# A change to a kernel

A Trainium2 kernel in Tile. Each change is traced through the code before it is run; then its result is given, and at the end why.

## The inputs

From the reference program:

~~~python
kernel_name = 'mk_sandwich_d1_jaxref_r8_cf1b76'
~~~

The reference program's inputs, by name, type and shape:

~~~text
L0_attn_x: float32 [16, 256, 256]
L0_attn_W_Q: float32 [16, 256, 128]
L0_attn_W_K: float32 [16, 256, 128]
L0_attn_W_V: float32 [16, 256, 128]
L0_attn_W_O: float32 [16, 128, 256]
L0_attn_b_Q: float32 [16, 128]
L0_attn_b_K: float32 [16, 128]
L0_attn_b_V: float32 [16, 128]
L0_attn_b_O: float32 [256]
L0_ffn_gate_W_packed: int32 [2048, 128]
L0_ffn_gate_scales: float32 [2048, 8]
L0_ffn_up_W_packed: int32 [2048, 128]
L0_ffn_up_scales: float32 [2048, 8]
L0_ffn_down_W_packed: int32 [256, 1024]
L0_ffn_down_scales: float32 [256, 64]
~~~

## The kernel

This version passes the check below. Parts that the changes do not touch are left out, as marked.

~~~python
import math
from collections import deque
from contextlib import ExitStack
import concourse.bass as bass
import concourse.tile as tile
from concourse import mybir
from concourse._compat import with_exitstack
from concourse.masks import make_identity
# ... lines 9 to 14 stand in the diff
P = 128
NT = B * S
TB = 512
NBLK = NT // TB
NG = 8
BIG = 1.0e30
EPS = 1e-5
@with_exitstack
def kernel_body(
    ctx: ExitStack,
    tc: tile.TileContext,
    x: bass.AP,
    wq: bass.AP,
    wk: bass.AP,
    wv: bass.AP,
    wo: bass.AP,
# ... lines 31 to 41 left out
):
    nc = tc.nc
    qscale = -1.0 / math.sqrt(E)
    const = ctx.enter_context(tc.tile_pool(name="const", bufs=1))
    wp = ctx.enter_context(tc.tile_pool(name="w", bufs=2))
    work = ctx.enter_context(tc.tile_pool(name="work", bufs=2))
    small = ctx.enter_context(tc.tile_pool(name="small", bufs=3))
    dram = ctx.enter_context(tc.tile_pool(name="dram", bufs=1, space=bass.MemoryType.DRAM))
    ps = ctx.enter_context(tc.tile_pool(name="ps", bufs=1, space=bass.MemoryType.PSUM))
    def f(ap):
        return ap.bitcast(F32)
    ident = const.tile([P, P], F32, name="ident")
    make_identity(nc, ident)
# ... lines 55 to 58 left out
        compare_op=ALU.is_ge, fill=BIG, base=0, channel_multiplier=1,
    )
    mhalf = const.tile([P, 4], F32, name="mhalf")
    nc.gpsimd.memset(mhalf, -0.5)
    bqk = const.tile([P, 3, H], F32, name="bqk")
    bqs = const.tile([P, H], F32, name="bqs")
    boT = const.tile([P, 2], F32, name="boT")
    x1d = dram.tile([NT, D], F32, name="x1d")
    XT = {}
    ready = set()
    queue = [None]
    def dma(dst, src):
        if queue[0] is None:
            queue[0] = nc.sync.dma_start(dst, src).ins
            return
# ... lines 74 to 87 stand in the diff
            ins = op(dst, *args, **kw)
        last[ins.ins.engine] = ins.ins
# ... lines 90 to 110 stand in the diff
        return False
    def add(jobs, job):
        jobs.append([job, 0])
    def overdue(time):
# ... lines 115 to 127 stand in the diff
                if jobs is not splits:
                    for e in range(2):
                        credit[e] -= spent[e] - before[e]
    def finish(jobs):
        while jobs:
            step(jobs, True)
            overdue(now[0] + 2)
    def await_(found, key, jobs):
        while key not in found:
            step(jobs, True)
    def half(t, b, hf):
        r = b * TB + hf * S
        return t[r : r + S, :].rearrange("(t p) d -> p t d", p=P)
    def ln_stats(srcs):
        n = len(srcs)
        st = small.tile([P, 4, 6], F32, tag="st", name="st")
        mv = small.tile([P, 4, 2], F32, tag="mv", name="mv")
        rs = small.tile([P, 4], F32, tag="rs", name="rs")
        for t in range(n):
            run(nc.vector.bn_stats, st[:, t, :], srcs[t])
            if t % 2:
                yield
        for t in range(n):
            run(nc.vector.bn_aggr, mv[:, t, :], st[:, t, :])
        run(nc.vector.tensor_scalar, rs[:, :n], mv[:, :n, 1], EPS, None, ALU.add)
        run(nc.gpsimd.tensor_tensor, rs[:, :n], rs[:, :n], mhalf[:, :n], ALU.pow)
        yield
        return mv, rs
    def pairs_of_h(ap, out):
        return ap.rearrange("p (two h) -> p two h" if out else "p (h two) -> p two h", two=2)
    def ln_apply(dst, src, mv, rs, t):
        spent[1] += D
# ... lines 160 to 171 stand in the diff
        return work.tile([P, 4, D], F32, tag="wide", name=name, bufs=4)
    def spread(hop, tr):
        to = hop.rearrange("(k j) a n -> a j k n", k=4)
        for a in range(4):
            dma(to[a], tr[32 * a : 32 * (a + 1)])
    def turn_tokens(hop, xn):
        tr = wide("xtr").rearrange("p a b -> p (a b)").rearrange("p (k m i) -> p k m i", k=4, m=8)
        for kt in range(2):
            run(
                nc.vector.transpose,
                tr[:, :, 4 * kt : 4 * kt + 4, :].rearrange("p k t i -> p t k i"),
                xn[:, :, kt * P : (kt + 1) * P].rearrange("p t (k j) -> p t k j", k=4),
            )
            yield 1 + kt
        spread(hop, tr.rearrange("p k m i -> p k (m i)"))
        yield -3
    def split_tokens(key, hop):
        xr = wide("xr")
        dma(xr, hop)
        yield -5
        xr = xr.rearrange("p a (m i) -> p m a i", m=8)
        xt = work.tile([P, 2, 2, TB], F32R, tag="xT", name="xT", bufs=4)
        for kt in range(2):
            src = xr[:, 4 * kt : 4 * kt + 4]
            hi, lo = (xt[:, h, kt, :].rearrange("p (t a i) -> p t a i", t=4, a=4) for h in range(2))
            run(nc.scalar.copy, hi, src)
            run(nc.gpsimd.tensor_tensor, lo, src, f(hi), ALU.subtract)
            yield
        XT[key] = xt
        ready.add(key)
    def ln1(b):
        xs = [x_load(x, b, hf) for hf in range(2)]
        yield -4
        mv, rs = yield from ln_stats([xs[hf][:, t, :] for hf in range(2) for t in range(2)])
        xn = wide("xn")
        for t in range(4):
            ln_apply(xn[:, t, :], xs[t // 2][:, t % 2, :], mv, rs, t)
            yield
# ... lines 210 to 245 stand in the diff
    def w_raw(g, n):
        src = {"q": wq, "k": wk, "v": wv, "o": wo}[n]
        raw = work.tile([P, 512], F32, tag="raw", name=f"raw{n}", bufs=6)
        dma(raw, src[g])
        RAW[g, n] = raw
    def w_tile(n):
        return wp.tile([P, 2, 1024 if n == "v" else 512], F32R, tag=f"w{n}", name=f"w{n}", bufs=2)
    def w_view(w):
        return w.rearrange("p s (k c) -> p s k c", k=2)
    HALF = {}
    def w_split(p, n):
        raw = RAW.pop((p, n)).rearrange("p (k c) -> p k c", k=2)
        key, done = p, True
        if n == "v":
            key, done = p // 2, p % 2
            w = HALF.pop(key) if done else w_tile(n)
            if not done:
                HALF[key] = w
            wv_ = w_view(w)[:, :, :, (p % 2) * 256 : (p % 2 + 1) * 256]
        else:
            w = w_tile(n)
            wv_ = w_view(w)
        c = qscale if n == "q" else 1.0
        run(nc.scalar.activation, wv_[:, 0], raw, AF.Copy, scale=c)
        if n in "vo":
            run(nc.gpsimd.tensor_tensor, wv_[:, 1], raw, f(wv_[:, 0]), ALU.subtract)
        else:
            run(nc.vector.scalar_tensor_tensor, wv_[:, 1], raw, c, f(wv_[:, 0]), ALU.mult, ALU.subtract)
        ahead = p + (2 if n == "v" else 1)
        if ahead < NG:
            w_raw(ahead, n)
        if done:
            W[key, n] = w_view(w)
            late.append((now[0] + 2, w_keep, (key, n, w)))
# ... lines 280 to 282 left out
    def split(p, n):
        w_split(p, n)
        yield
# ... lines 286 to 301 left out
    MOVING_LAST = ((0, 0), (1, 0), (0, 1))
    STATIONARY_LAST = ((0, 0), (0, 1), (1, 0))
    def mm3(o, terms, passes=STATIONARY_LAST, start=True, stop=True, shared=False):
        todo = [(lhs(a), rhs(c)) for lhs, rhs in terms for a, c in passes]
        for i, (lhs, rhs) in enumerate(todo):
            run(
                nc.tensor.matmul, o, lhs, rhs, start=start and i == 0, stop=stop and i == len(todo) - 1, skip_group_check=shared
            )
    units = [(b, g, j) for b in range(NBLK) for g in range(NG) for j in range(2)]
    N = len(units)
    pairs = [(b, g) for b in range(NBLK) for g in range(NG)]
    Q, K, V, PR, TR, HOP, PT, PH, Z, PO = {}, {}, {}, {}, {}, {}, {}, {}, {}, {}
    def st_qk(i):
        b, g, j = units[i]
        h = 2 * g + j
        await_(ready, (1, b), urgent)
        await_(W, (i // 2, "k"), splits)
        await_(W, (i // 2, "q"), splits)
        xt = XT[1, b]
        wk_, wq_ = W[i // 2, "k"], W[i // 2, "q"]
        cols = slice(j * E, (j + 1) * E)
        pk = ps.tile([P, TB], F32, tag="pk", name="pk")
        mm3(pk, [(lambda a, kt=kt: wk_[:, a, kt, cols], lambda c, kt=kt: xt[:, c, kt, :]) for kt in range(2)], MOVING_LAST)
        kh = work.tile([P, TB], F32R, tag="kh", name="kh")
        kl = work.tile([P, TB], F32R, tag="kl", name="kl")
        kr = work.tile([P, 2, P], F32, tag="kr", name="kr")
        bias = bqk[:, 1, h : h + 1]
        run(nc.scalar.activation, kh, pk, AF.Identity, bias=bias)
        run(nc.scalar.activation, kr, pk.rearrange("p (a c) -> p a c", a=2)[:, :, 0:P], AF.Identity, bias=bias)
        run(nc.vector.scalar_tensor_tensor, kl, pk, bias, f(kh), ALU.add, ALU.subtract)
        K[i] = (kh, kl, kr)
        pq = ps.tile([P, TB], F32, tag="pq", name="pq")
        mm3(pq, [(lambda a, kt=kt: wq_[:, a, kt, cols], lambda c, kt=kt: xt[:, c, kt, :]) for kt in range(2)], MOVING_LAST)
        qh = work.tile([P, 2, P], F32R, tag="qh", name="qh")
        ql = work.tile([P, 2, P], F32R, tag="ql", name="ql")
        qr = work.tile([P, 2, P], F32, tag="qr", name="qr")
# ... lines 338 to 345 stand in the diff
        await_(W, (w, "v"), splits)
        xt, wt = XT[1, w // (NG // 2)], W[w, "v"]
        pv = ps.tile([P, 4 * E], F32, tag="pv", name="pv")
        tok = slice(bi * S + hf * P, bi * S + hf * P + P)
        mm3(pv, [(lambda a, kt=kt: xt[:, a, kt, tok], lambda c, kt=kt: wt[:, c, kt, :]) for kt in range(2)])
        if hf == 0:
            if bi == 0:
                V[w] = [
# ... lines 354 to 363 stand in the diff
        pr = work.tile([P, 3, 2, P], F32, tag="pr", name="pr")
        mn = small.tile([P, 2, 2], F32, tag="mn", name="mn")
        sm = small.tile([P, 2, 2], F32, tag="sm", name="sm")
        rc = small.tile([P, 2, 2], F32, tag="rc", name="rc")
        parts = ((0, slice(0, 1)), (1, slice(1, 3)))
        scb = []
        for bi in range(2):
            sc = ps.tile([P, 3 * P], F32, tag="sc", name="sc", bufs=2)
            ks = slice(bi * S, (bi + 1) * S)
            run(nc.tensor.matmul, sc[:, 0:P], qr[:, bi, :], kr[:, bi, :], start=True, stop=True)
            mm3(sc[:, P:], [(lambda a: (qh, ql)[a][:, bi, :], lambda c: (kh, kl)[c][:, ks])])
            for q, cs in ((0, slice(0, P)), (1, slice(P, 3 * P))):
                run(
                    nc.vector.tensor_tensor_reduce,
                    sc[:, cs], sc[:, cs], mask[:, 2 * P - (cs.stop - cs.start) :], scale=1.0, scalar=3.0e38,
                    op0=ALU.add, op1=ALU.min, accum_out=mn[:, bi, q : q + 1],
                )
# ... lines 381 to 395 stand in the diff
                    ALU.mult, ALU.mult,
                )
        PR[u] = pr
# ... lines 399 to 410 stand in the diff
        spread(HOP[u], TR.pop(u).rearrange("p k m i -> p k (m i)"))
    def st_b(u):
        pt = work.tile([P, 4, 6, 32], F32, tag="pt", name="pt")
        dma(pt.rearrange("p a m i -> p a (m i)"), HOP.pop(u))
        PT[u] = pt
    def st_p(u):
        pt = PT.pop(u).rearrange("p a m i -> p m a i")
        ph = work.tile([P, 2, 2, P], F32R, tag="ph", name="ph")
# ... lines 419 to 427 stand in the diff
        ph, pl, pd = PH.pop(u)
        vh, vl, vr = V[u // 4]
        e = slice(u % 4 * E, (u % 4 + 1) * E)
        pz = ps.tile([P, TB], F32, tag="pz", name="pz")
        for bi in range(2):
            o = pz[:, bi * S : (bi + 1) * S]
            mm3(o, [(lambda a: (vh, vl)[a][:, bi, e], lambda c: (ph, pl)[c][:, :, bi, :])], MOVING_LAST, stop=False)
            run(nc.tensor.matmul, o[:, P:], vr[:, bi, e], pd[:, bi, :], start=False, stop=True)
# ... lines 436 to 443 stand in the diff
        await_(W, (p, "o"), splits)
        w = W[p, "o"]
        z = [Z[2 * p + j] for j in range(2)]
        if g == 0:
            PO[b, dh] = ps.tile([P, TB], F32, tag=f"po{dh}", name="po")
        po = PO[b, dh]
        cols = slice(dh * P, (dh + 1) * P)
        mm3(
            po, [(lambda a, j=j: w[:, a, j, cols], lambda c, j=j: z[j][c]) for j in range(2)], MOVING_LAST,
            start=g == 0, stop=g == NG - 1, shared=True,
        )
# ... lines 455 to 461 stand in the diff
        return wide("oback").rearrange("p a b -> p (a b)").rearrange("p (a h t j) -> p a h t j", a=4, h=2, t=4)
    def back(tr, dh, src):
        return run(
            nc.vector.transpose, tr[:, :, dh].rearrange("p a t j -> p t a j"),
            src.rearrange("p (t a j) -> p t a j", t=4, a=4),
        )
    def back_load(tr):
        hop = dram.tile([P, 4, 2 * P], F32, tag="ohop", name="ohop", bufs=2)
        spread(hop, tr.rearrange("p a h t j -> p a (h t j)"))
        yield -3
        o = wide("o")
        dma(o, hop)
        yield -5
        o = o.rearrange("p k (h t j) -> p t h k j", h=2, t=4)
        return [o[:, t] for t in range(4)]
    def cols4(ap):
        return ap.rearrange("p (h k j) -> p h k j", h=2, k=4)
    HOP2 = {}
    def mid(b, oT):
        tr = back_tile()
        for dh in range(2):
            back(tr, dh, oT[:, dh])
            yield 1 + dh
        o = yield from back_load(tr)
        xs = [x_load(x, b, hf) for hf in range(2)]
        xt = [xs[t // 2][:, t % 2, :] for t in range(4)]
        mv, rs = yield from ln_stats(o)
        att = wide("att")
        for t in range(4):
            ln_apply(cols4(att[:, t, :]), o[t], mv, rs, t)
            yield
        for hf in range(2):
            run(nc.gpsimd.tensor_tensor, xs[hf], xs[hf], att[:, 2 * hf : 2 * hf + 2, :], ALU.add)
            yield
        mv, rs = yield from ln_stats(xt)
        for hf in range(2):
            dma(half(x1d, b, hf), xs[hf])
        xn = wide("xn")
        for t in range(4):
            ln_apply(pairs_of_h(xn[:, t, :], True), pairs_of_h(xt[t], False), mv, rs, t)
            yield
        HOP2[b] = dram.tile([P, 4, 2 * P], F32, name=f"xhop{b}")
        yield from turn_tokens(HOP2[b], xn)
        ready.add((0, b))
# ... lines 506 to 526 stand in the diff
        if then:
# ... lines 528 to 613 stand in the diff
        nb = ln_shift(mv, rs, 4)
        yield
        fa = wide("fa")
        for t in range(4):
# ... lines 618 to 624 stand in the diff
    def end_now(b, oT, tags):
        fa = wide("fa")
        for hf in range(2):
# ... lines 628 to 668 stand in the diff
        odd = i % 2 == 1
        if p >= 0 and not odd and p < len(pairs):
            b, g = pairs[p]
            if g == 0 and b + 1 < NBLK:
                add(urgent, ln1(b + 1))
            if b == 0 and g == 7:
                pieces = [(fg, n) for fg in range(NG) for n in "gud"]
# ... lines 676 to 683 stand in the diff
            st_o(p - 1, i % 2)
        slot()
        if i + 4 < N:
            st_qk(i + 4)
        if 0 <= i + 3 < N:
            st_t(i + 3)
        if 0 <= i < N:
            st_z(i)
        if i + 4 < N:
            st_v(i + 4)
        if 0 <= i + 2 < N:
            st_b(i + 2)
        if 0 <= i + 3 < N:
            st_w(i + 3)
        for pn, n in ((p + 1, "o"), (p + 5, "v")) if odd else ((p + 3, "k"), (p + 3, "q")):
            if pn > {"o": -1, "v": 2}.get(n, 0):
                w_get(pn, n)
# ... lines 701 to 735 stand in the diff
    import numpy as np
    import concourse.bacc as bacc
    from concourse.bass_utils import run_bass_kernel_spmd
    a = {n.removeprefix("L0_"): np.asarray(v) for n, v in inputs.items()}
    def heads(w):
        return w.reshape(NG, 2, 2, P, E).transpose(0, 3, 2, 1, 4).reshape(NG, P, 512)
    def rows(w):
        return w.reshape(NG, P, 2, P).transpose(0, 3, 2, 1).reshape(NG, P, 256)
    def row_scales(s):
        return s.reshape(NG, P, 2, 8).transpose(0, 3, 2, 1).reshape(NG, 8, 256)
    laid = {
        "x": a["attn_x"].reshape(NT, D),
        "wq": heads(a["attn_W_Q"]),
        "wk": heads(a["attn_W_K"]),
        "wv": heads(a["attn_W_V"]),
        "wo": a["attn_W_O"].reshape(NG, 2, E, D).transpose(0, 2, 1, 3).reshape(NG, P, 512),
# ... lines 752 to 763 left out
    arrays, args = {}, []
    for name, v in laid.items():
        v = np.ascontiguousarray(v)
        arrays[f"in_{name}"] = v
        args.append(nc.dram_tensor(f"in_{name}", v.shape, mybir.dt.from_np(v.dtype), kind="ExternalInput").ap())
    for i, (shape, dtype) in enumerate(_OUTS):
# ... lines 770 to 775 left out
~~~

## The check

Each version is built for the chip and then run in the instruction-level simulator with its race detector on. The run must end, and the outputs must be finite and agree with the reference within bounds. A version can fail by a data race, a semaphore race, a deadlock, NaN or inf, wrong values, a read of memory that it has not written, or a refusal by the build. The simulator fills memory that was never written with NaN and refuses most reads of bytes that still belong to an earlier tile. Tile gives a tile its slot at its first write; tiles of one tag take their slots in the order in which the code first writes them, while other ready work may be reordered; a deadlock over slots is found when the kernel is built. The race detector takes semaphore waits and drains, with what follows from them, as order. Queue order serves between TensorE's matmuls and transposes, except in the row-tile case below; on another engine it does not order a compute instruction's write after an earlier compute instruction's read, whatever the distance. It also counts as data races, when nothing orders them, two engines on one PSUM bank and 32-partition quadrant, reads included; two matmuls from different row tiles of one tiling mode into one bank and quadrant; and two Pool instructions in which different Q7 cores both read or both write the same 16 partitions, the cores being counted from each operand's start partition. A wait on an engine's compute instruction covers its earlier compute instructions. Most reads of SBUF or PSUM bytes last written under another tensor's name are refused, padding included.

## Change 1, to the kernel above

~~~diff
--- before.py
+++ after.py
@@ -9,6 +9,7 @@
 F32 = mybir.dt.float32
 F32R = mybir.dt.float32r
 I32 = mybir.dt.int32
+BF16 = mybir.dt.bfloat16
 AF = mybir.ActivationFunctionType
 ALU = mybir.AluOpType
 B, S, D, H, E, FF = 16, 256, 256, 16, 128, 2048
@@ -74,14 +75,13 @@
         with tc.issue_after(queue[0]):
             queue[0] = nc.sync.dma_start(dst, src).ins
     last = {}
-    strict = [False]
     spent = [0, 0]
     def run(op, dst, *args, **kw):
         if op.__self__ in (nc.vector, nc.gpsimd):
             cols = max(math.prod(ap.shape[1:]) for ap in (dst, args[0]))
+            if op == nc.vector.tensor_scalar:
+                cols //= 2
             spent[op.__self__ is nc.gpsimd] += 100 + cols
-        if not strict[0]:
-            return op(dst, *args, **kw)
         with ExitStack() as behind:
             for m in last.values():
                 behind.enter_context(tc.issue_after(m))
@@ -90,21 +90,14 @@
         return ins
     urgent, behind, splits, idle = deque(), deque(), deque(), deque()
     now = [0]
-    marks = {}
     late = deque()
-    def front(ins):
-        marks[ins.ins.engine] = ins.ins
     def step(jobs, force=False):
         while jobs and (force or jobs[0][1] <= now[0]):
-            with ExitStack() as after:
-                if not strict[0]:
-                    for m in marks.values():
-                        after.enter_context(tc.issue_after(m))
-                try:
-                    wait = next(jobs[0][0]) or 1
-                except StopIteration:
-                    jobs.popleft()
-                    continue
+            try:
+                wait = next(jobs[0][0]) or 1
+            except StopIteration:
+                jobs.popleft()
+                continue
             jobs[0][1] = now[0] + abs(wait)
             if wait > 0:
                 return True
@@ -115,13 +108,13 @@
         while late and late[0][0] <= time:
             _, do, args = late.popleft()
             do(*args)
-    share = [480, 480]
+    share = [480, 560]
     credit = [0, 0]
     def slot():
         now[0] += 1
         overdue(now[0])
         for e in range(2):
-            credit[e] = min(credit[e] + share[e], 2 * share[e])
+            credit[e] = min(credit[e] + share[e], 4 * share[e])
         for jobs in (urgent, splits, behind, idle):
             before = list(spent)
             if (jobs is splits or min(credit) > 0) and step(jobs):
@@ -160,12 +153,15 @@
         run(nc.gpsimd.tensor_scalar, dst, src, mv[:, t, 0:1], rs[:, t : t + 1], ALU.subtract, ALU.mult)
     def ln_shift(mv, rs, n):
         nb = small.tile([P, 4], F32, tag="nb", name="nb")
-        nc.vector.scalar_tensor_tensor(nb[:, :n], mv[:, :n, 0], -1.0, rs[:, :n], ALU.mult, ALU.mult)
+        run(nc.vector.scalar_tensor_tensor, nb[:, :n], mv[:, :n, 0], -1.0, rs[:, :n], ALU.mult, ALU.mult)
         return nb
     def ln_apply_act(dst, src, nb, rs, t):
-        nc.scalar.activation(dst, src, AF.Identity, bias=nb[:, t : t + 1], scale=rs[:, t : t + 1])
-    def x_load(src, b, hf):
-        xs = work.tile([P, 2, D], F32, tag="xs", name="xs", bufs=4)
+        run(nc.scalar.activation, dst, src, AF.Identity, bias=nb[:, t : t + 1], scale=rs[:, t : t + 1])
+    def x_load(src, b, hf, tag=None):
+        if tag:
+            xs = work.tile([P, 3, D], F32, tag=tag, name="xs")[:, 0:2]
+        else:
+            xs = work.tile([P, 2, D], F32, tag="xs", name="xs", bufs=4)
         dma(xs, half(src, b, hf))
         return xs
     def wide(name):
@@ -210,36 +206,38 @@
         hop = dram.tile([P, 4, 2 * P], F32, tag="xhop", name="xhop", bufs=2)
         yield from turn_tokens(hop, xn)
         yield from split_tokens((1, b), hop)
-    def to_xT(b, hf, xn, tag):
-        tp = ps.tile([P, 2, S], F32, tag=tag, name="tpx")
-        for kt in range(2):
-            for t in range(2):
-                nc.tensor.transpose(
-                    tp[:, kt, t * P : (t + 1) * P], xn[:, t, kt * P : (kt + 1) * P], ident
-                )
-        if hf == 0:
-            XT[1, b] = work.tile([P, 2, 2, TB], F32R, tag="xT", name="xT", bufs=4)
-        cols = slice(hf * S, (hf + 1) * S)
-        hi, lo = XT[1, b][:, 0, :, cols], XT[1, b][:, 1, :, cols]
-        nc.scalar.copy(hi, tp)
-        return nc.vector.tensor_tensor(lo, tp, f(hi), ALU.subtract)
-    def ln1_now(b):
-        xs = [x_load(x, b, hf) for hf in range(2)]
-        yield
-        mvrs = [None, None]
+    def first_tokens():
+        xs = [x_load(x, 0, hf) for hf in range(2)]
+        yield
+        stats = []
         for hf in range(2):
-            mvrs[hf] = yield from ln_stats([xs[hf][:, t, :] for t in range(2)])
+            stats.append((yield from ln_stats([xs[hf][:, t, :] for t in range(2)])))
+        w_split(0, "k")
         xn = wide("xn")
+        nb = ln_shift(*stats[1], 2)
+        for t in range(2):
+            mv, rs = stats[0]
+            run(
+                nc.vector.tensor_scalar,
+                xn[:, t, :], xs[0][:, t, :], mv[:, t, 0:1], rs[:, t : t + 1], ALU.subtract, ALU.mult,
+            )
+        for t in range(2):
+            ln_apply_act(xn[:, 2 + t, :], xs[1][:, t, :], nb, stats[1][1], t)
+        w_split(0, "q")
+        xt = XT[1, 0] = work.tile([P, 2, 2, TB], F32R, tag="xT", name="xT", bufs=4)
         for hf in range(2):
-            for t in range(2):
-                mv, rs = mvrs[hf]
-                nc.vector.tensor_scalar(
-                    xn[:, 2 * hf + t, :], xs[hf][:, t, :], mv[:, t, 0:1], rs[:, t : t + 1], ALU.subtract, ALU.mult
-                )
-        w_split(0, "k")
-        for hf in range(2):
-            front(to_xT(b, hf, xn[:, 2 * hf : 2 * hf + 2, :], ("pk", "pq")[hf]))
-        ready.add((1, b))
+            tp = ps.tile([P, 2, S], F32, tag=("pk", "pq")[hf], name="tpx")
+            for kt in range(2):
+                for t in range(2):
+                    run(
+                        nc.tensor.transpose,
+                        tp[:, kt, t * P : (t + 1) * P], xn[:, 2 * hf + t, kt * P : (kt + 1) * P], ident,
+                    )
+            cols = slice(hf * S, (hf + 1) * S)
+            hi, lo = xt[:, 0, :, cols], xt[:, 1, :, cols]
+            run(nc.scalar.copy, hi, tp)
+            run(nc.vector.tensor_tensor, lo, tp, f(hi), ALU.subtract)
+        ready.add((1, 0))
     W = {}
     RAW = {}
     WD = {}
@@ -338,8 +336,8 @@
         bias = bqs[:, h : h + 1]
         pq2 = pq.rearrange("p (a c) -> p a c", a=2)
         run(nc.scalar.activation, qh, pq2[:, :, P:], AF.Identity, bias=bias)
-        front(run(nc.scalar.activation, qr, pq2[:, :, 0:P], AF.Identity, bias=bias))
-        front(run(nc.vector.scalar_tensor_tensor, ql, pq2[:, :, P:], bias, f(qh), ALU.add, ALU.subtract))
+        run(nc.scalar.activation, qr, pq2[:, :, 0:P], AF.Identity, bias=bias)
+        run(nc.vector.scalar_tensor_tensor, ql, pq2[:, :, P:], bias, f(qh), ALU.add, ALU.subtract)
         Q[i] = (qh, ql, qr)
     def st_v(k):
         w, (hf, bi) = k // 4, divmod(k % 4, 2)
@@ -354,10 +352,10 @@
                     work.tile([P, 2, 4 * E], t, tag=n, name=n) for t, n in ((F32R, "vh"), (F32R, "vl"), (F32, "vr"))
                 ]
             vh, vl, _ = V[w]
-            front(run(nc.scalar.copy, vh[:, bi], pv))
-            front(run(nc.vector.tensor_tensor, vl[:, bi], pv, f(vh[:, bi]), ALU.subtract))
+            run(nc.scalar.copy, vh[:, bi], pv)
+            run(nc.vector.tensor_tensor, vl[:, bi], pv, f(vh[:, bi]), ALU.subtract)
         else:
-            front(run(nc.scalar.copy, V[w][2][:, bi], pv))
+            run(nc.scalar.copy, V[w][2][:, bi], pv)
     def st_s(u):
         qh, ql, qr = Q.pop(u)
         kh, kl, kr = K.pop(u)
@@ -381,15 +379,13 @@
             scb.append(sc.rearrange("p (a c) -> p a c", a=3))
         for bi in range(2):
             for q, cs in parts:
-                front(
-                    run(
+                run(
                         nc.scalar.activation, pr[:, cs, bi, :], scb[bi][:, cs, :], AF.Exp,
                         bias=mn[:, bi, q : q + 1], scale=-1.0, accum_out=sm[:, bi, q : q + 1],
                     )
-                )
         slot()
         for bi in range(2):
-            front(run(nc.vector.reciprocal, rc[:, bi, :], sm[:, bi, :]))
+            run(nc.vector.reciprocal, rc[:, bi, :], sm[:, bi, :])
             for q, cs in parts:
                 run(
                     nc.gpsimd.tensor_scalar, pr[:, cs, bi, :], pr[:, cs, bi, :], rc[:, bi, q : q + 1], 1.0,
@@ -399,12 +395,10 @@
     def st_t(u):
         pr = PR.pop(u)
         tr = work.tile([P, 4, 6, 32], F32, tag="tr", name="tr")
-        front(
-            run(
+        run(
                 nc.vector.transpose,
                 tr.rearrange("p k m i -> p m k i"), pr.rearrange("p c b (k j) -> p (c b) k j", k=4)
             )
-        )
         TR[u] = tr
     def st_w(u):
         HOP[u] = dram.tile([P, 4, 6 * 32], F32, tag="hop", name="hop", bufs=4)
@@ -419,9 +413,9 @@
         pl = work.tile([P, 2, 2, P], F32R, tag="pl", name="pl")
         pd = work.tile([P, 2, P], F32, tag="pd", name="pd")
         four = [t.rearrange("p c b (a i) -> p (c b) a i", a=4) for t in (ph, pl)]
-        front(run(nc.scalar.copy, four[0], pt[:, 0:4]))
+        run(nc.scalar.copy, four[0], pt[:, 0:4])
         run(nc.gpsimd.tensor_tensor, four[1], pt[:, 0:4], f(four[0]), ALU.subtract)
-        front(run(nc.scalar.copy, pd.rearrange("p b (a i) -> p b a i", a=4), pt[:, 4:6]))
+        run(nc.scalar.copy, pd.rearrange("p b (a i) -> p b a i", a=4), pt[:, 4:6])
         PH[u] = (ph, pl, pd)
     def st_z(u):
         b, g, j = units[u]
@@ -436,8 +430,8 @@
         zh = work.tile([P, TB], F32R, tag="zh", name="zh", bufs=3)
         zl = work.tile([P, TB], F32R, tag="zl", name="zl", bufs=3)
         bias = bqk[:, 2, 2 * g + j : 2 * g + j + 1]
-        front(run(nc.scalar.activation, zh, pz, AF.Identity, bias=bias))
-        front(run(nc.vector.scalar_tensor_tensor, zl, pz, bias, f(zh), ALU.add, ALU.subtract))
+        run(nc.scalar.activation, zh, pz, AF.Identity, bias=bias)
+        run(nc.vector.scalar_tensor_tensor, zl, pz, bias, f(zh), ALU.add, ALU.subtract)
         Z[u] = (zh, zl)
     def st_o(p, dh):
         b, g = pairs[p]
@@ -455,7 +449,7 @@
         if g == NG - 1:
             if dh == 0:
                 PO[b] = wide("oT").rearrange("p a b -> p (a b)").rearrange("p (h n) -> p h n", h=2)
-            front(run(nc.scalar.activation, PO[b][:, dh], po, AF.Identity, bias=boT[:, dh : dh + 1]))
+            run(nc.scalar.activation, PO[b][:, dh], po, AF.Identity, bias=boT[:, dh : dh + 1])
             if dh == 1:
                 add(behind, mid(b, PO.pop(b)))
     def back_tile():
@@ -506,21 +500,20 @@
     FW = {}
     FD = {}
     FSRC = {"g": (gp, gs), "u": (up, us), "d": (dp, ds)}
-    def f_tile(n):
-        return wp.tile([P, 2, 2, 256], F32R, tag=f"f{n}", name=f"w{n}", bufs=2)
     LD = {}
-    def f_temp(dtype, name):
-        return work.tile([P, 2, 256], dtype, tag="raw", name=name, bufs=6)
     def f_load(g, n):
         psrc, ssrc = FSRC[n]
-        ld = f_temp(F32, "ld")
+        ld = work.tile([P, 2, 256], F32, tag="raw", name="ld", bufs=6)
         pk, sc = ld[:, 0, :].bitcast(I32), ld[:, 1, :]
         dma(pk, psrc[g])
         dma(sc, ssrc[g].unsqueeze(1).to_broadcast([8, 16, 256]))
         LD[g, n] = pk, sc
     def f_make(g, n, then):
         pk, sc = LD.pop((g, n))
-        c, sg, t, v = f_temp(I32, "codes"), f_temp(F32, "sg"), f_temp(F32, "t"), f_temp(F32, "v")
+        def small_tile(dtype, name):
+            return work.tile([P, 2, 256], dtype, tag="code", name=name, bufs=3)
+        c = work.tile([P, 2, 256], I32, tag="raw", name="codes", bufs=6)
+        sg, t, v = small_tile(BF16, "sg"), small_tile(BF16, "t"), small_tile(BF16, "v")
         run(nc.vector.tensor_scalar, c[:, 0, :], pk, 15, None, ALU.bitwise_and)
         run(nc.vector.tensor_scalar, c[:, 1, :], pk, 4, 15, ALU.arith_shift_right, ALU.bitwise_and)
         yield
@@ -528,86 +521,207 @@
             f_load(*then)
         run(nc.vector.tensor_scalar, sg, c, 8.0, -2.0, ALU.is_ge, ALU.mult)
         run(nc.vector.tensor_scalar, c, c, 7, None, ALU.bitwise_and)
-        yield
-        run(nc.vector.tensor_scalar, t, c, 4.0, 0.5, ALU.max, ALU.mult)
-        run(nc.vector.scalar_tensor_tensor, v, c, 0.5, t, ALU.mult, ALU.add)
-        yield
-        run(nc.vector.tensor_scalar, t, c, 6.0, 8.0, ALU.max, ALU.subtract)
-        run(nc.gpsimd.tensor_tensor, v, v, t, ALU.add)
+        run(nc.vector.tensor_scalar, t, c, 2.0, 8.0, ALU.mult, ALU.subtract)
+        yield
+        run(nc.vector.scalar_tensor_tensor, v, c, 0.5, t, ALU.mult, ALU.max)
+        run(nc.vector.scalar_tensor_tensor, v, c, 2.0, v, ALU.subtract, ALU.max)
         yield
         run(nc.vector.scalar_tensor_tensor, v, sg, 1.0, v, ALU.add, ALU.mult)
-        run(nc.gpsimd.tensor_tensor, v, v, sc.unsqueeze(1).to_broadcast([P, 2, 256]), ALU.mult)
-        yield
-        w = f_tile(n) if strict[0] else w_view(w_tile("kqo"["gud".index(n)]))
-        run(nc.scalar.copy, w[:, 0], v)
-        run(nc.gpsimd.tensor_tensor, w[:, 1], v, f(w[:, 0]), ALU.subtract)
+        scb = sc.unsqueeze(1).to_broadcast([P, 2, 256])
+        if n == "d":
+            full = work.tile([P, 2, 256], F32, tag="raw", name="full", bufs=6)
+            w = f_tile(n)
+            run(nc.gpsimd.tensor_tensor, full, v, scb, ALU.mult)
+            yield
+            run(nc.scalar.copy, w[:, 0], full)
+            run(nc.gpsimd.tensor_tensor, w[:, 1], full, f(w[:, 0]), ALU.subtract)
+        else:
+            full = work.tile([P, 8, P], F32, tag="eight", name="full", bufs=1)
+            run(nc.gpsimd.tensor_tensor, full[:, 0:4].rearrange("p (k c) n -> p k (c n)", k=2), v, scb, ALU.mult)
+            yield
+            a11, a21, a12, a22, s1, s2, s3, s4 = (full[:, m] for m in range(8))
+            for o, l, r, op in (
+                (s1, a21, a22, ALU.add), (s2, s1, a11, ALU.subtract), (s3, a11, a21, ALU.subtract),
+                (s4, a12, s2, ALU.subtract),
+            ):
+                run(nc.gpsimd.tensor_tensor, o, l, r, op)
+            yield
+            w = f_tile("u")
+            run(nc.scalar.copy, w[:, 0], full)
+            run(nc.gpsimd.tensor_tensor, w[:, 1, 0:4], full[:, 0:4], f(w[:, 0, 0:4]), ALU.subtract)
+            yield
+            run(nc.gpsimd.tensor_tensor, w[:, 1, 4:8], full[:, 4:8], f(w[:, 0, 4:8]), ALU.subtract)
         late.append((now[0] + 2, f_keep, (g, n, w)))
         yield
+    def f_tile(n):
+        if n == "d":
+            return wp.tile([P, 2, 2, 256], F32R, tag="fd", name="wd", bufs=2)
+        if n == "g":
+            return wp.tile([P, 2, 1024], F32R, tag="wv", name="wg", bufs=2).rearrange("p s (m c) -> p s m c", m=8)
+        return wp.tile([P, 2, 8, P], F32R, tag="fs", name="wu", bufs=2)
     def f_keep(g, n, w):
-        FD[g, n] = dram.tile([P, 2, 2, 256], F32, name=f"f{n}{g}")
+        FD[g, n] = dram.tile(list(w.shape), F32, name=f"f{n}{g}")
         dma(FD[g, n], f(w))
-    def f_get(sb, g, n):
-        if sb < NBLK // 2:
+    def f_get(k, n):
+        sb, g = divmod(k, NG)
+        if sb < NSB:
             while (g, n) not in FD:
                 step(idle, True)
                 overdue(now[0] + 2)
             w = f_tile(n)
             dma(f(w), FD[g, n])
-            FW[sb, g, n] = w
+            FW[k, n] = w
+    NSB = NBLK // 2
+    NGRP = NSB * NG
+    X = {}
     I = {}
-    def st_gu(q, c):
-        sb, g, bb = parts[q]
-        b = 2 * sb + bb
-        await_(ready, (2, b), urgent)
-        for n in "gu":
-            await_(FW, (sb, g, n), idle)
-        xt = XT[2, b]
-        wg, wu = FW[sb, g, "g"], FW[sb, g, "u"]
-        cols = slice(c * P, (c + 1) * P)
-        pg = ps.tile([P, TB], F32, tag=("pk", "pq")[c], name="pg")
-        mm3(pg, [(lambda a, kt=kt: wg[:, a, kt, cols], lambda s, kt=kt: xt[:, s, kt, :]) for kt in range(2)], MOVING_LAST)
-        pu = ps.tile([P, TB], F32, tag="sc", name="pu", bufs=2)
-        mm3(pu, [(lambda a, kt=kt: wu[:, a, kt, cols], lambda s, kt=kt: xt[:, s, kt, :]) for kt in range(2)], MOVING_LAST)
-        ge = work.tile([P, TB], F32, tag="kh", name="ge")
-        nc.scalar.activation(ge, pg, AF.Gelu_apprx_tanh)
-        it = work.tile([P, TB], F32, tag="kl", name="it")
-        nc.vector.tensor_tensor(it, pu, ge, ALU.mult)
-        th, tl, bufs = (("zh", "zl", 3), ("ph", "pl", 2))[c]
-        ih = work.tile([P, TB], F32R, tag=th, name="ih", bufs=bufs)
-        il = work.tile([P, TB], F32R, tag=tl, name="il", bufs=bufs)
-        front(nc.scalar.copy(ih, it))
-        front(nc.vector.tensor_tensor(il, it, f(ih), ALU.subtract))
-        I[q, c] = (ih, il)
+    def x_ops(sb):
+        xr = []
+        for b in (2 * sb, 2 * sb + 1):
+            xr.append(wide("xr"))
+            dma(xr[-1], HOP2[b])
+            yield -1
+        yield -5
+        def block(kt, bb):
+            return xr[bb].rearrange("p a (m i) -> p m a i", m=8)[:, 4 * kt : 4 * kt + 4]
+        def four(ap):
+            return ap.rearrange("p (t a i) -> p t a i", t=4, a=4)
+        ops = X[sb] = {}
+        def put(name, hi, lo, src):
+            run(nc.scalar.copy, four(hi), src)
+            run(nc.gpsimd.tensor_tensor, four(lo), src, f(four(hi)), ALU.subtract)
+            ops[name] = hi, lo
+        def pair():
+            t = work.tile([P, 2, 2, TB], F32R, tag="xT", name="xT", bufs=4)
+            return [(t[:, 0, k], t[:, 1, k]) for k in range(2)]
+        def less(o, a, b):
+            run(nc.gpsimd.tensor_tensor, o, a, b, ALU.subtract)
+        x11, x12, x21, x22 = block(0, 0), block(0, 1), block(1, 0), block(1, 1)
+        p1, p2 = pair()
+        put("11", *p1, x11)
+        yield
+        put("21", *p2, x21)
+        yield
+        t1, t3, t4 = x11, x12, x21
+        less(t1, x12, x11)
+        yield
+        less(t3, x22, x12)
+        yield
+        t2 = four(sb_tile("raw", "xsum", 6))
+        less(t2, x22, t1)
+        yield
+        p1, p2 = pair()
+        put("t2", *p1, t2)
+        yield
+        less(t4, t2, x21)
+        yield
+        put("t1", *p2, t1)
+        yield
+        w = w_tile("k")
+        put("t3", w[:, 0], w[:, 1], t3)
+        yield
+        w = w_tile("q")
+        put("22", w[:, 0], w[:, 1], x22)
+        yield
+        hi = work.tile([P, TB], F32R, tag="ph", name="xh")
+        lo = work.tile([P, TB], F32R, tag="pl", name="xl")
+        put("t4", hi, lo, t4)
+        yield
+    def sb_tile(tag, name, bufs):
+        return work.tile([P, TB], F32, tag=tag, name=name, bufs=bufs)
+    class Two:
+        def __init__(self, k, n):
+            self.k, self.n = k, n
+            self.w = FW[k, n]
+            self.tag = "pk" if n == "g" else "pq"
+        def product(self, bank, slot_, op, start):
+            sb = self.k // NG
+            while sb not in X or op not in X[sb]:
+                step(idle if idle and sb else behind, True)
+                overdue(now[0] + 2)
+            hl = X[sb][op]
+            mm3(bank, [(lambda a: self.w[:, a, slot_], lambda c: hl[c])], MOVING_LAST, start=start, shared=True)
+        def copy(self, bank, tag, bufs=2):
+            t = sb_tile(tag, "part", bufs)
+            run(nc.scalar.copy, t, bank)
+            return t
+        def done(self, c, bb, a, op, b, engine=None):
+            t = sb_tile("raw", "sum", 6)
+            run((engine or nc.vector).tensor_tensor, t, a, b, op)
+            if self.n == "g":
+                run(nc.scalar.activation, t, t, AF.Gelu_apprx_tanh)
+                GE[self.k, c, bb] = t
+            else:
+                run(nc.vector.tensor_tensor, t, t, GE.pop((self.k, c, bb)), ALU.mult)
+                tag, pool = (("vh", work), ("vl", work), ("vr", work), ("wo", wp))[2 * bb + c]
+                i = pool.tile([P, 2, TB], F32R, tag=tag, name="inter", bufs=2)
+                run(nc.scalar.copy, i[:, 0], t)
+                run(nc.vector.tensor_tensor, i[:, 1], t, f(i[:, 0]), ALU.subtract)
+                I[self.k, c, bb] = i
+        def m1(self):
+            self.a = ps.tile([P, TB], F32, tag=self.tag, name="pa")
+            self.product(self.a, 0, "11", True)
+            self.m1_ = self.copy(self.a, "kh")
+        def m2(self):
+            d = ps.tile([P, TB], F32, tag="sc", name="pd2", bufs=2)
+            self.product(d, 2, "21", True)
+            self.done(0, 0, d, ALU.add, self.m1_)
+        def m6(self):
+            self.product(self.a, 5, "t2", False)
+            self.u2 = self.copy(self.a, "kl")
+        def m5(self):
+            self.f = ps.tile([P, TB], F32, tag="sc", name="pf", bufs=2)
+            self.product(self.f, 4, "t1", True)
+            self.m5_ = self.copy(self.f, "zh", 3)
+        def m7(self):
+            self.product(self.a, 6, "t3", False)
+            self.u3 = self.copy(self.a, "zl", 3)
+            self.done(1, 1, self.u3, ALU.add, self.m5_, nc.gpsimd)
+        def m3(self):
+            self.product(self.f, 7, "22", False)
+            self.done(0, 1, self.f, ALU.add, self.u2)
+        def m4(self):
+            e = ps.tile([P, TB], F32, tag=self.tag, name="pe")
+            self.product(e, 3, "t4", True)
+            self.done(1, 0, self.u3, ALU.subtract, e)
+    GE = {}
+    GRP = {}
+    def part(k, name):
+        if k < NGRP:
+            for n in "gu":
+                if (k, n) not in GRP:
+                    GRP[k, n] = Two(k, n)
+                getattr(GRP[k, n], name)()
     ACC = {}
     X1 = {}
-    def st_d(q, halves, cs=(0, 1)):
-        sb, g, bb = parts[q]
+    def st_d(k, bb, dh):
+        if not 0 <= k < NGRP:
+            return
+        sb, g = divmod(k, NG)
         b = 2 * sb + bb
-        await_(FW, (sb, g, "d"), idle)
-        w = FW[sb, g, "d"]
+        w = FW[k, "d"]
         tags = (("po0", "po1"), ("pv", "pz"))[bb]
-        for dh in halves:
-            if g == 0 and 0 in cs:
-                ACC[b, dh] = ps.tile([P, TB], F32, tag=tags[dh], name="pd")
-            po = ACC[b, dh]
-            cols = slice(dh * P, (dh + 1) * P)
-            mm3(
-                po, [(lambda a, k=k: w[:, a, k, cols], lambda s, k=k: I[q, k][s]) for k in cs], MOVING_LAST,
-                start=g == 0 and 0 in cs, stop=g == NG - 1 and 1 in cs, shared=True,
-            )
-            if g == NG - 1 and 1 in cs:
-                if sb < NBLK // 2 - 1:
-                    if dh == 0:
-                        ACC[b] = back_tile()
-                    front(back(ACC[b], dh, po))
-                    if dh == 1:
-                        add(urgent, end(b, ACC.pop(b)))
-                else:
-                    if dh == 0:
-                        ACC[b] = wide("oT").rearrange("p a b -> p (a b)").rearrange("p (h n) -> p h n", h=2)
-                    front(nc.scalar.copy(ACC[b][:, dh], po))
-                    if dh == 1:
-                        add(urgent, end_now(b, ACC.pop(b), tags))
+        if g == 0:
+            ACC[b, dh] = ps.tile([P, TB], F32, tag=tags[dh], name="pd")
+        po = ACC[b, dh]
+        cols = slice(dh * P, (dh + 1) * P)
+        mm3(
+            po, [(lambda a, c=c: w[:, a, c, cols], lambda s, c=c: I[k, c, bb][:, s]) for c in range(2)], MOVING_LAST,
+            start=g == 0, stop=g == NG - 1, shared=True,
+        )
+        if g == NG - 1:
+            if sb < NSB - 1:
+                if dh == 0:
+                    ACC[b] = back_tile()
+                back(ACC[b], dh, po)
+                if dh == 1:
+                    add((urgent, behind)[bb], end(b, ACC.pop(b)))
+            else:
+                if dh == 0:
+                    ACC[b] = wide("oT").rearrange("p a b -> p (a b)").rearrange("p (h n) -> p h n", h=2)
+                run(nc.scalar.copy, ACC[b][:, dh], po)
+                if dh == 1:
+                    add(urgent, end_now(b, ACC.pop(b), tags))
     def end(b, tr):
         o = yield from back_load(tr)
         mv, rs = yield from ln_stats(o)
@@ -618,7 +732,7 @@
             ln_apply_act(cols4(fa[:, t, :]), o[t], nb, rs, t)
             yield
         for hf in range(2):
-            nc.gpsimd.tensor_tensor(X1[b][hf], X1[b][hf], fa[:, 2 * hf : 2 * hf + 2, :], ALU.add)
+            run(nc.gpsimd.tensor_tensor, X1[b][hf], X1[b][hf], fa[:, 2 * hf : 2 * hf + 2, :], ALU.add)
             yield
         for hf in range(2):
             dma(half(out, b, hf), X1[b][hf])
@@ -628,41 +742,35 @@
             tp = ps.tile([P, 2, D], F32, tag=tags[hf], name="tpo")
             for t in range(2):
                 for dh in range(2):
-                    nc.tensor.transpose(
-                        tp[:, t, dh * P : (dh + 1) * P], oT[:, dh, (2 * hf + t) * P : (2 * hf + t + 1) * P], ident
+                    run(
+                        nc.tensor.transpose,
+                        tp[:, t, dh * P : (dh + 1) * P], oT[:, dh, (2 * hf + t) * P : (2 * hf + t + 1) * P], ident,
                     )
             mv, rs = yield from ln_stats([tp[:, t, :] for t in range(2)])
             nb = ln_shift(mv, rs, 2)
             for t in range(2):
                 ln_apply_act(fa[:, 2 * hf + t, :], tp[:, t, :], nb, rs, t)
-            (nc.vector if b == NBLK - 1 else nc.gpsimd).tensor_tensor(
-                X1[b][hf], X1[b][hf], fa[:, 2 * hf : 2 * hf + 2, :], ALU.add
-            )
+            run(nc.vector.tensor_tensor, X1[b][hf], X1[b][hf], fa[:, 2 * hf : 2 * hf + 2, :], ALU.add)
             dma(half(out, b, hf), X1[b][hf])
             yield
-    def scale_bias():
-        nc.gpsimd.tensor_scalar(bqs, bqk[:, 0, :], qscale, 1.0, ALU.mult, ALU.mult)
-        yield
-    first = ln1_now(0)
+    first = first_tokens()
     next(first)
-    for n in "kqvo":
+    for n in "kqv":
         w_raw(0, n)
     dma(bqk[:, 0, :], bq)
     dma(bqk[:, 1, :], bk)
     dma(bqk[:, 2, :], bv)
     dma(boT, bo)
     w_raw(1, "v")
+    w_raw(0, "o")
     warm = ps.tile([P, 4, P], F32, tag="pz", name="warm")
     for n in range(24):
-        nc.tensor.transpose(warm[:, n % 4, :], ident, ident)
+        run(nc.tensor.transpose, warm[:, n % 4, :], ident, ident)
     add(urgent, first)
     finish(urgent)
-    add(urgent, scale_bias())
-    for p, n in ((0, "q"), (0, "v"), (1, "v")):
-        add(splits, split(p, n))
-    finish(urgent)
-    finish(splits)
-    strict[0] = True
+    run(nc.gpsimd.tensor_scalar, bqs, bqk[:, 0, :], qscale, 1.0, ALU.mult, ALU.mult)
+    for p in range(2):
+        w_split(p, "v")
     w_get(2, "v")
     for i in range(-4, N + 2):
         p = i // 2
@@ -676,8 +784,8 @@
                 f_load(*pieces[0])
                 for m, piece in enumerate(pieces):
                     add(idle, f_make(*piece, pieces[m + 1] if m + 1 < len(pieces) else None))
-            if b == NBLK - 1 and 4 <= g < 6:
-                add(urgent, split_tokens((2, g - 4), HOP2[g - 4]))
+            if b == NBLK - 1 and g == 2:
+                add(behind, x_ops(0))
         if 0 <= i + 3 < N:
             st_s(i + 3)
         if 0 <= p - 1 < len(pairs):
@@ -701,35 +809,42 @@
         if 0 <= i + 1 < N:
             st_p(i + 1)
         slot()
-        if i == N - 4:
+        if i == N - 5:
             for n in "gud":
-                f_get(0, 0, n)
-    parts = [(sb, g, bb) for sb in range(NBLK // 2) for g in range(NG) for bb in range(2)]
-    strict[0], share[:] = False, (4000, 4000)
-    for q in range(len(parts) + 1):
-        stages = []
-        if q < len(parts):
-            sb, g, bb = parts[q]
-            if g == 3 and sb + 1 < NBLK // 2:
-                b = 2 * sb + 2 + bb
-                await_(ready, (0, b), behind)
-                add(urgent, split_tokens((2, b), HOP2[b]))
-            if g == NG - 2:
-                b = 2 * sb + bb
-                X1[b] = [x_load(x1d, b, hf) for hf in range(2)]
-            stages.extend((st_gu, (q, c)) for c in range(2))
-        if 0 < q < len(parts):
-            stages.extend((st_d, (q - 1, (hf,))) for hf in range(2))
-            stages = [stages[n] for n in (0, 2, 1, 3)]
-        elif q > 0:
-            stages.extend((st_d, (q - 1, (0, 1), (c,))) for c in range(2))
-        for st, args in stages:
-            st(*args)
-            for _ in range(2 if q < 2 or q >= len(parts) - 2 else 1):
-                slot()
-        if q < len(parts) and bb == 0:
+                f_get(0, n)
+        if i >= N - 3:
+            for name in (("m1",), ("m2",), ("m6",), (), ())[i - (N - 3)]:
+                part(0, name)
+    share[:] = 500, 800
+    for k in range(NGRP + 1):
+        sb, g = divmod(k, NG)
+        if k < NGRP:
+            if g == 3 and sb + 1 < NSB:
+                while not {(0, 2 * sb + 2), (0, 2 * sb + 3)} <= ready:
+                    step(behind, True)
+                add(idle, x_ops(sb + 1))
+            if g == NG - 1:
+                for b in (2 * sb, 2 * sb + 1):
+                    X1[b] = [x_load(x1d, b, hf, ("pr", "tr")[b % 2]) for hf in range(2)]
+        if k > 0:
+            for name in ("m1", "m2", "m6"):
+                part(k, name)
+        st_d(k - 1, 1, 0)
+        slot()
+        part(k, "m5")
+        slot()
+        part(k, "m7")
+        st_d(k - 1, 1, 1)
+        slot()
+        part(k, "m3")
+        st_d(k - 1, 0, 0)
+        slot()
+        part(k, "m4")
+        st_d(k - 1, 0, 1)
+        if k < NGRP:
             for n in "gud":
-                f_get(*((sb, g + 1) if g + 1 < NG else (sb + 1, 0)), n)
+                f_get(k + 1, n)
+        slot()
     finish(urgent)
 _OUTS = [((NT, D), "float32")]
 def kernel(**inputs):
~~~

### Trace

1. Hunks in order.
 - `BF16` is added.
 - `strict`, `marks` and `front` go, and `run` always chains behind `last`.
 - Shares and the credit cap change.
 - `ln_shift`, `ln_apply_act` and the transposes go through `run`.
 - `x_load` may use the tags `pr` and `tr`.
 - `first_tokens` replaces `ln1_now`.
 - `f_make` decodes in bf16 (tag `code`) and builds eight blocks (tag `eight`). Its outputs go to `wv`, `fs` or `fd`.
 - `x_ops` and `Two` form a seven-product scheme for gate and up. Among others, they use `pk`, `pq`, `sc`, `raw`, `kh`, `kl`, `zh`, `zl`, `vh`, `vl`, `vr`, `wo`, `wk`, `wq`, `ph`, `pl` and `xT`.
 - `st_d`, the startup and the tail loop are rewritten.

2. Does the 4-bit decode keep its values? `t = 2c-8`, then `max(0.5c, t)`, then `max(c-2, v)`. For c = 0..7 this gives 0, .5, 1, 1.5, 2, 3, 4, 6. All are exact in bf16. `sg` is 0 or -2, and `(sg+1)*v` restores the sign. The scale multiply writes F32 `full`. No loss.

3. Algebra. `full[:, 0:4]` viewed `(k c)` gives slot 0 = k0c0, 1 = k0c1, 2 = k1c0, 3 = k1c1. The names `a11, a21, a12, a22` therefore mean (output, contraction). Slots 4..7 are s1 = a21+a22, s2 = s1-a11, s3 = a11-a21, s4 = a12-s2.
 The x side gives t1 = x12-x11, t2 = x22-t1, t3 = x22-x12, t4 = t2-x21.
 - m1+m2 = a11x11+a12x21, which is output (0,0).
 - `a` then adds s2·t2 to give u2, and s3·t3 to give u3.
 - (1,1) = u3+s1·t1. (0,1) = s1·t1+s4·x22+u2. (1,0) = u3-a22·t4.
 Expanding (1,0): u3 = a11x11+s2t2+s3t3, and subtracting a22·t4 leaves a21x11+a22x21. The identities hold.

4. Do the in-place updates destroy an operand? `put("11")` precedes `less(t1, x12, x11)`. t3 overwrites x12 after t1 has read it. `put("21")` precedes `less(t4, t2, x21)`. x22 is never overwritten. Every source is read before it is replaced.

5. PSUM flags. `m1` uses start True, `m6` and `m7` start False on the same bank. `m5` starts `f` and `m3` continues it. By the Trainium skill's PSUM page, accumulation continues where bits remain set; ScalarE reads do not clear them. Only one accumulation group uses each bank meanwhile. For group 0, `m1` runs at i=N-3, `m2` at N-2, `m6` at N-1. The last `st_qk` is at N-5 and the last `st_s` at N-4, so `pk`, `pq` and `sc` are free for them. Copies between `m1` and `m6` are tracked on the same tile, so engines do not collide. `m4` asks for a new `pk` after u3 was copied, which releases the old one.

6. Operand legality. `done` reads at most one PSUM input: `d`, `self.f` or `e` against an SBUF partner. The GpSimd form in `m7` reads `u3` and `m5_`, both SBUF. `end_now` now adds on VectorE from SBUF. Pool never touches PSUM.

7. Space, in KiB per partition.
 - work: xs 8, xT 32, wide 16, raw 12, kh/kl/kr 10, q 6, v 24, pr/tr/pt 18, ph/pl/pd 10, zh/zl 12. That is 148.
 - w: wk, wq, wo 24, wv 16. The old fg/fu/fd were 24; the new fd 8 and fs 16 are also 24.
 - The old sum is 212 before constants, already above the roughly 208 that the SBUF page quotes, and it passed. The budget here is evidently larger.
 - New tags: `code` 3×1024 B and `eight` 4096 B, together 7168 B.
 - 219 KiB is 224256 B. Constants are about 1856 B if the mask is 2P wide, `small` about 864 B. The sum is near 226976 B against 229376 B active, which fits narrowly. The mask's allocation is left out.
 - Reused tags do not grow: `[P, 3, D]` is 3072 B like `pr`, and `inter` is 4096 B like `vh` and `wo`.

8. Slots during attention. Before, strict mode used `f_tile(n)` with its own tags. Now gate tiles take `wv`, which has two slots. v(w) is read by `st_v` at i = 4w-4..4w-1. Its fetch is at `w_get(p + 5, "v")`, near i = 4w-7 if the odd index does it; `w_get` is left out. Can a fetch waiting on a gate tile block that tile's own `f_keep` DMA, which queues behind it? The fetch can take v(w-1)'s slot, freed at i = 4w-5. If the fetch is at 4w-7, `st_z` there uses PT loaded by `st_b` at 4w-7, before the fetch. `tr` has two buffers and one is free. So this direction then likely proceeds.

9. The opposite direction: the ScalarE copy that first writes `wg` while v(w-1) and v(w) are both held. It would wait for `st_v` at 4w-6 and 4w-5. The second needs `pv`, released by a ScalarE copy chained behind the blocked one. That would be a cycle if the job step falls between the fetch, if that is at 4w-7, and `st_v` at 4w-6. Three of twelve slots are exposed; outside them only one further `st_v` is needed, and that runs. Which slots the eight gate pieces meet depends on the credits and on the omitted `w_get`. The risk stays open.

10. `x_ops(0)` holds one `wk` and one `wq` slot from about b=7, g=2. A fetch k(p+3) then waits for k(p+2), last read by `st_qk(i+5)`. That matmul needs only xt, k and a `pk` already drained, so it proceeds. For `ph`, `st_z(i)` precedes `st_p(i+1)`, which frees the other slot. `xT` holds two per super-block out of four.

11. Tail. `vh`, `vl`, `vr` and `wo` each hold two inter tiles: group k's tile and k-1's until `st_d(k-1)`. `I[k,0,0]` from `m2` takes the slot freed by k-2. `m5` of k writes no inter tile. `m7` writes (1,1) in `wo`, `m3` (0,1) in `vr`'s partner set, each with two buffers. `st_d` for bb=1 reads (0,1) and (1,1) of k-1, complete by then. FW prefetch k+1 follows the last read of k-1.

12. Startup. `w_split(0,"k")` and `(0,"q")` come after `w_raw`, since `first` is resumed only after the loads. `bqs` is written before `st_qk`. `HOP2[0]` and `[1]` exist at b=7, and later blocks are awaited through `ready`.

13. Weighing. No race or stale read was found. The algebra and PSUM grouping close. The riskiest new access is the gate tile's first write in `wv`, with a possible slot cycle; the own-slot route in step 8 closes one half, the timing of the job steps decides the rest. The space is tight but adds up. The forecast is a pass, with deadlock as the main alternative.

Verdict before the run: it passes the check (chance of passing: 60 in 100).

### Result

The version deadlocked.

~~~text
DeadlockException: Deadlock detected!
Tile fa_16264 (needed by I-16265, InstActivation from kernel.py::88) is waiting for a slot of tag 'wide' of pool 'work' (bufs=4); all of that tag's slots are held by fa_16248, o_15947, o_15987, xr_16250.
Tile pe_16319 (needed by I-16320, InstMatmult from kernel.py::88) is waiting for a slot of tag 'pk' of pool 'ps' (bufs=1); all of that tag's slots are held by pa_16201.
If the tiles on a line above must be live at the same time, raise bufs= for their tag or give some of them another tag.
  line 887, in kernel: with tile.TileContext(nc) as tc:
~~~

## Trying a fix

Tag `wide` has four slots. They are held by `o_15947` and `o_15987`, by `fa_16248`, and by `xr_16250`; `fa_16264` waits. Two `end` jobs therefore overlap a new `x_ops`, whose first possible overlap is at `k` = 11. `add((urgent, behind)[bb], end(...))` lets the two ends advance side by side, each wanting an `o` and an `fa`, and `add(idle, x_ops(sb + 1))` adds two `xr`: six tiles. `run` chains ScalarE in code order, so the later writes of `fa_16248`, the last readers of both `o` and the reader of `xr_16250` stand behind blocked I-16265. The last copy that drains `pa_16201`, `u3` in `m7`, stands there too, hence the `pe_16319` line. A repair must keep ends and `x_ops` apart in code order. Draining the ends just before `x_ops` is queued does so at no space.

~~~diff
--- before.py
+++ after.py
@@ -823,4 +823,7 @@
                 while not {(0, 2 * sb + 2), (0, 2 * sb + 3)} <= ready:
                     step(behind, True)
+                if sb:
+                    finish(urgent)
+                    finish(behind)
                 add(idle, x_ops(sb + 1))
             if g == NG - 1:
~~~

At `k` = 11 and 19 every reader of the ends' `o` and `fa` now precedes the first `xr` write, so the peak is two `o` and two `fa`, exactly four. When the next ends start, two `xr` and two `oback` are again four, and each `o` follows the `t4` put. No space is added. The drain places many end instructions together, but they wait only on earlier ones. Races or wrong values that the deadlock hid remain the main risk. Chance of passing: 72 in 100.

The patched version passed the check.

The run confirms that draining `urgent` and `behind` before `x_ops(sb + 1)` removes the deadlock; the patched version was not run on a chip. The fault is cured. Given up is the overlap of `end` jobs with the next `x_ops`. The cause's "must keep ends and `x_ops` apart" is too strong: the message also offers `bufs=` or another tag.

## Why change 1 failed

The rule comes from the message and the code: a slot of `wide` is freed only after all accessors of its holder, so the build deadlocks when every holder has an accessor that stands behind the instruction that waits for a slot. Before the change, all `end` jobs shared the one queue `urgent` with the tail's `split_tokens`, and the tail ran with `strict[0]` False, so its instructions were not all chained behind `last`.

On a chip. The build stops while the instructions are being ordered, so no program exists and nothing reaches a chip.

The trace in hindsight. No step followed the `wide` tag. Step 7 entered it as bytes ("wide 16"), and step 11, on the tail, traced the `vh` to `wo` tags but no background job. The trace never asked whether these jobs overlap. The print shows that they can: `slot()` can step `urgent`, `behind` and `idle` in one call, and the change spreads its jobs over all three.

Step 9 had the right mechanism, a first write blocking a chained engine, but applied it only to `wv`. Steps 1, 8, 9 and 13 are also wrong that `f_make` puts gate tiles in `wv`: for gate and up alike it calls `f_tile("u")`, which has the tag `fs`. Only `f_get` calls `f_tile("g")`, first at `i == N - 5`, and a DMA writes that tile first, so the cycle through a ScalarE copy into `wv` cannot arise. Step 11 also misplaces a tile: `2 * bb + c` puts `m3`'s (0,1) in `vr` itself, not a "partner set". Step 13 named deadlock as the main alternative, but rested it on the wrong tag.

To carry over. When a change moves background jobs onto separate queues and chains every instruction behind the last on each engine, add up how many tiles of each shared tag all jobs can hold at once and compare with `bufs`, then, where they exceed it, check that at least one holder's release is not queued behind the waiter.
